# A change to a kernel

A Trainium2 kernel in raw Bass. Each change is traced through the code before it is run; then its result is given, and at the end why.

## The inputs

The reference program's inputs, by name, type and shape:

~~~text
x: float32 [16, 56, 128]
ctx_1024: float32 [16, 1500, 128]
mask_BxS2_bk0: bool [16, 1500]
mask_BxS_bk0: bool [16, 56]
g_xattn: float32 [2]
g_ffn: float32 [2]
L0_xattn_Wq: float32 [128, 1024]
L0_xattn_Wkv: float32 [128, 2048]
L0_xattn_Wout: float32 [1024, 128]
L0_xattn_bout: float32 [128]
L0_ffn_input_ids: int32 [2, 64]
L0_ffn_gate_w: float32 [16, 128]
L0_ffn_gate_b: float32 [16]
L0_ffn_w13: float32 [16, 128, 128]
L0_ffn_w2: float32 [16, 128, 64]
L0_ffn_w13_s: float32 [128, 128]
L0_ffn_w2_s: float32 [128, 64]
L1_xattn_Wq: float32 [128, 128]
L1_xattn_Wk: float32 [128, 128]
L1_xattn_Wv: float32 [128, 128]
L1_xattn_gru_wih: float32 [384, 128]
L1_xattn_gru_whh: float32 [384, 128]
L1_xattn_gru_bih: float32 [384]
L1_xattn_gru_bhh: float32 [384]
L1_xattn_slot_norm_w: float32 [128]
L1_xattn_input_norm_w: float32 [128]
L1_ffn_gate_w: float32 [128, 32]
L1_ffn_gate_b: float32 [32]
L1_ffn_w1: float32 [32, 128, 512]
L1_ffn_b1: float32 [32, 512]
L1_ffn_w2: float32 [32, 512, 128]
L1_ffn_b2: float32 [32, 128]
~~~

## The kernel

This version passes the check below. Parts that the changes do not touch are left out, as marked.

~~~python
from contextlib import ExitStack
import concourse.bass as bass
from concourse import mybir
F32 = mybir.dt.float32
BF16 = mybir.dt.bfloat16
I32 = mybir.dt.int32
U32 = mybir.dt.uint32
U8 = mybir.dt.uint8
ALU = mybir.AluOpType
ACT = mybir.ActivationFunctionType
AX = mybir.AxisListType
B, S, D, M = 16, 56, 128, 1500
T = B * S
HALF = T // 2
NT = T // 128
H, DH = 16, 64
QT = 128 // H
TILES = S // QT
BT = B * TILES
KB, KN = 4, M // 4
KP, KC = 125, 3
ITEMS = BT * KB
BIG = 1e30
NOTHING = BT
UNUSED = BT + 1
KEY_BUFS = 4
AHEAD = 2
E0, F0, TOP0, ROUTE = 16, 64, 4, 2.5
PAIRS = E0 // 2
PARTS = 96
CP, CC = 125, 12
GB = 8
GROUPS = B // GB
QB = GB // 2
# ... lines 35 to 39 left out
PHASES = 2 * ITERS
KW = 129
WIDE = 96
# ... lines 43 to 49 left out
def build_program(nc, t):
    with ExitStack() as ctx:
        def sb(name, shape, dt=F32):
            return ctx.enter_context(nc.sbuf_tensor(name, shape, dt))
# ... lines 54 to 56 left out
        ones = sb("ones", [128, 128])
        ones_b = sb("ones_b", [128, 128], BF16)
        ident = sb("ident", [128, 128])
        before = sb("before", [128, 128])
# ... lines 61 to 66 left out
        gates = sb("gates", [128, 4])
        bout = sb("bout", [128, 1])
        xT = sb("xT", [128, T])
        xln = sb("xln", [128, T])
        ln_tiles = sb("ln_tiles", [128, 3 * T])
        cen, sq, rstd = (ln_tiles[:, k * T:(k + 1) * T] for k in range(3))
# ... lines 73 to 75 left out
        MO = folded[:, H * 128:].rearrange("p (h j) -> p h j", h=H)
# ... lines 77 to 80 left out
        rms = sb("rms", [CP, B, CC])
        rkey = sb("rkey", [CP, B, CC])
        qm8 = sb("qm8", [BT, QT], U8)
        keepq = sb("keepq", [BT, QT])
        act_q = sb("act_q", [BT, 1])
        act_k = sb("act_k", [BT, KB])
        any_k = sb("any_k", [BT, 1])
        active = sb("active", [BT, KB])
        prefix = sb("prefix", [BT, KB])
        rowsum = sb("rowsum", [BT, 1])
        rank = sb("rank", [BT, KB])
        firstc = sb("firstc", [BT, KB])
        lastc = sb("lastc", [BT, KB])
# ... lines 94 to 102 stand in the diff
        m_before = sb("m_before", [128, 2])
        m_block = sb("m_block", [128, 2])
        m_minus = sb("m_minus", [128, 2])
        gate_bout = sb("gate_bout", [128, 1])
        gw0 = sb("gw0", [128, E0])
        gb0 = sb("gb0", [128, E0])
        ws = sb("ws", [128, 2 * F0])
        w2s = sb("w2s", [F0, 128])
        sc0 = sb("sc0", [128, NT, E0])
# ... lines 112 to 144 left out
        gidx = sb("gidx", [128, TOP1, NT], I32)
        sidx = sb("sidx", [128, TOP1, NT], I32)
# ... lines 147 to 152 left out
        work = sb("work", [128, 4 * CC * S + 7 * HALF])
# ... lines 154 to 156 left out
        def carve(n, where="region"):
            tile = {"region": region, "work": work, "early": early, "early_rest": early_rest}[where]
            used[where] += n
            assert used[where] <= tile.shape[1]
            return tile[:, used[where] - n:used[where]]
        tilesT = carve(H * (T + 2 * QT)).rearrange("p (h s) -> p h s", h=H)
# ... lines 163 to 168 left out
        item_bt = carve(ITEMS + AHEAD).bitcast(I32)
        item_blk = carve(ITEMS + AHEAD).bitcast(I32)
        item_dst = carve(ITEMS + AHEAD).bitcast(I32)
        mctx = [carve(CC * 128, "early") for _ in range(KEY_BUFS)]
        hot_r = [carve(ITEMS // 2, "early").bitcast(BF16) for _ in range(KB)]
        iota_r = carve(ITEMS, "early")
        km8 = carve(376, "early").bitcast(U8)
        key_sel = carve(B * B, "early")[:CP, :].rearrange("p (b j) -> p b j", b=B)
        keep_d = carve(BT * QT, "work")
        not_first = carve(ITEMS + AHEAD, "work")
        first_neg = carve(ITEMS + AHEAD, "work")
        rescale = carve(ITEMS + AHEAD, "early_rest")
        l_block = carve(ITEMS + AHEAD, "early_rest")
# ... lines 182 to 185 left out
        PT = carve(KC * 128, "work").rearrange("p (c r) -> p c r", c=KC)
# ... lines 187 to 194 left out
        combT = carve(T // 2, "early").bitcast(BF16)
        parts = carve(NT * PARTS // 2, "early").bitcast(BF16).rearrange("p (n r) -> p n r", n=NT)
        ident_b = carve(64, "early").bitcast(BF16)
        sg = [carve(HALF, "early") for _ in range(2)]
        hh = [carve(HALF, "early") for _ in range(2)]
# ... lines 200 to 202 left out
        A = [carve(CC * S, "work").rearrange("p (c s) -> p c s", c=CC) for _ in range(2)]
# ... lines 204 to 209 left out
        xtok = folded[:, 0:T].rearrange("p (n d) -> p n d", n=NT)
        rtok = folded[:, T:2 * T].rearrange("p (n d) -> p n d", n=NT)
        ysr = folded[:, 2 * T:2 * T + SLOTS].rearrange("p (n d) -> p n d", n=ST)
# ... lines 213 to 220 left out
        yg = early_w[:, 0:2, 0:T]
        ps = ctx.enter_context(nc.psum_tensor("ps", [128, 8, 512], F32))
# ... lines 223 to 240 left out
        gates_ok = sem("gates_ok")
# ... lines 242 to 250 left out
        x_new = sem("x_new")
# ... lines 252 to 262 left out
        rk_sd = sem("rk_sd")
        rk_ok = sem("rk_ok")
# ... lines 265 to 269 left out
        plan_hot = sem("plan_hot")
        plan_list = sem("plan_list")
        items_ok = sem("items_ok")
# ... lines 273 to 278 left out
        p_exp = sem("p_exp")
# ... lines 280 to 288 left out
        y_mm = sem("y_mm")
        pair_ok = sem("pair_ok")
        y_keep = sem("y_keep")
        keep_mm = sem("keep_mm")
# ... lines 293 to 351 left out
        ye_mm = sem("ye_mm")
        ye_ok = sem("ye_ok")
        yt_mm = sem("yt_mm")
        yt_ev = sem("yt_ev")
        out_s = sem("out_s")
        xe_dram = t["xe_scratch"]
        ys_dram = t["ys_scratch"]
        block = ctx.enter_context(nc.Block())
        def half(h):
# ... lines 361 to 366 stand in the diff
            for g in range(GROUPS):
                phase(g, 0, g * PHASES)
                with eng.Fori(0, ITERS - 1) as it:
                    for w in (1, 2):
                        phase(g, w, eng.snap(it * 2 + (g * PHASES + w)))
                phase(g, PHASES - 1, g * PHASES + PHASES - 1)
        def quad(g, k):
            return slice((g * 2 + k) * QS, (g * 2 + k + 1) * QS)
        def slot_rows_after(c):
# ... lines 376 to 383 left out
        def _(sp):
            sp.dma_start(xT[:, :], t["xT"]).then_inc(ld_x, 16)
            ctx_b = t["ctx"].rearrange("b (p c) d -> b p (c d)", p=CP)
            def load_batch(dst, b, done):
                for p0, p1 in ((0, 112), (112, CP)):
                    sp.dma_start(dst[p0:p1, :], ctx_b[bass.ds(b, 1), p0:p1, :].rearrange("a p c -> (a p) c")).then_inc(done, 16)
            load_batch(mctx[0], 0, ld_mctx[0])
            for dst, name in ((wqT, "wqT"), (wkT, "wkT")):
                sp.dma_start(dst, t[name]).then_inc(ld_attn, 16)
            load_batch(mctx[1], 1, ld_mctx[1])
            for dst, name in ((wvT, "wvT"), (wo, "wo")):
                sp.dma_start(dst, t[name]).then_inc(ld_attn, 16)
            for r in range(TILES):
                sp.dma_start(km8[r * B:(r + 1) * B, 0:M], t["kv_mask"]).then_inc(ld_mask, 16)
            sp.dma_start(qm8[:, :], t["q_mask"]).then_inc(ld_mask, 16)
            for k in range(2, KEY_BUFS):
                load_batch(mctx[k], k, ld_mctx[k])
            small = [(gates_in[:, 0:2], t["g_xattn"].to_broadcast([128, 2])),
                     (gates_in[:, 2:4], t["g_ffn"].to_broadcast([128, 2])),
                     (bout[:, :], t["bout"]), (gw0[:, :], t["gw0"]), (gb0[:, :], t["gb0"].to_broadcast([128, E0])),
# ... lines 404 to 407 left out
            assert len(small) == SMALL
            for dst, src in small:
                sp.dma_start(dst, src).then_inc(ld_small, 16)
            with sp.Fori(1, B // KEY_BUFS) as i:
                for k in range(KEY_BUFS):
                    sp.wait_ge(key_sq, i * KEY_BUFS + (k - KEY_BUFS + 1))
                    sp.wait_ge(key_add, i * KEY_BUFS + (k - KEY_BUFS + 1))
                    load_batch(mctx[k], i * KEY_BUFS + k, ld_mctx[k])
            sp.wait_ge(items_ok, 1)
            n = sp.value_load(item_n[0:1, 0:1], min_val=1, max_val=ITEMS)
            def load_item(j, k):
                blk = sp.value_load(item_blk[0:1, bass.ds(j, 1)], min_val=0, max_val=B * KB - 1)
                sp.wait_ge(s_mm, j + 1)
                sp.dma_start(ictxT[k], t["ctxT_blk"][bass.ds(blk, 1), :, :].rearrange("a p c -> (a p) c")).then_inc(ld_itemT[k], 16)
                sp.dma_start(mask_row[k][0:1, 0:KN], t["kv_blk"][bass.ds(blk, 1), :]).then_inc(ld_itemT[k], 16)
            with sp.Fori(0, (n + 1) // 2) as i:
                for k in range(2):
                    load_item(sp.snap(i * 2 + k), k)
# ... lines 426 to 432 stand in the diff
                        sp.wait_ge(u_mm, (g * PHASES - 2) * HB + 2 * s + 2)
                    for p0, p1 in ((0, 112), (112, CP)):
                        sp.dma_start(keys[p0:p1, s, :, 0:128],
                                     ctx_b[g * GB + s, p0:p1, :].rearrange("p (c d) -> p c d", c=CC)).then_inc(ld_keys[s], 16)
                    sp.dma_start(keysT[:, s, :], t["ctxT"][g * GB + s]).then_inc(ld_keys[s], 16)
            sp.wait_ge(u_mm, GROUPS * PHASES * HB)
            for e in range(0, E1 - EARLY, 4):
                sp.dma_start(late_w[:, e:e + 4, :], t["w12"][:, EARLY + e:EARLY + e + 4, :]).then_inc(ld_late[e // 4], 16)
            sp.wait_ge(st_xe, 16 * TOP1 * NT)
            for part, (j0, j1) in enumerate(((0, 8), (8, ST))):
                sp.dma_start(xe[:, j0:j1, :], xe_dram[j0 * 128:j1 * 128, :].rearrange("(n p) d -> p n d", p=128)).then_inc(ld_xe[part], 16)
            for c in range(YC):
                sp.wait_ge(yt_ev, c + 1)
                j0, j1 = 4 * c, min(4 * c + 4, ST)
                sp.dma_start(ys_dram[j0 * 128:j1 * 128, :].rearrange("(n p) d -> p n d", p=128), ysr[:, j0:j1, :]).then_inc(st_ys, 16)
            for j0, j1 in ((0, 4), (4, NT)):
                sp.wait_ge(out_s, 2 * j1)
                sp.dma_start(t["out"].rearrange("(n p) d -> p n d", p=128)[:, j0:j1, :], xtok[:, j0:j1, :]).then_inc(st_out, 16)
            sp.wait_ge(st_out, 32)
        @block.gpsimd
        def _(gp):
            gp.memset(mean_w[:, :], 1.0 / D).then_inc(const, 1)
            gp.memset(ones[:, :], 1.0).then_inc(const, 1)
# ... lines 456 to 461 left out
            gp.affine_select(out=ident[:, :], in_=ident[:, :], compare_op=ALU.not_equal, fill=1.0, base=0,
                             pattern=[[-1, 128]], channel_multiplier=1).then_inc(const, 1)
            gp.affine_select(out=before[:, :], in_=ones[:, :], compare_op=ALU.is_gt, fill=0.0, base=0,
                             pattern=[[1, 128]], channel_multiplier=-1).then_inc(const, 1)
            gp.affine_select(out=bstep[:, :], in_=ones[:BT, 0:TILES - 1], compare_op=ALU.is_ge, fill=0.0,
                             base=-B, pattern=[[-B, TILES - 1]], channel_multiplier=1).then_inc(const, 1)
            gp.affine_select(out=key_sel[:, :, :], in_=key_sel[:, :, :], compare_op=ALU.not_equal, fill=1.0 / M,
                             base=0, pattern=[[1, B], [-1, B]], channel_multiplier=0).then_inc(const, 1)
            gp.iota(iota_e[:, :], pattern=[[1, E1]], base=0, channel_multiplier=0,
                    allow_small_or_imprecise_dtypes=True).then_inc(const, 1)
            gp.iota(iota_r, pattern=[[1, ITEMS]], base=0, channel_multiplier=0,
                    allow_small_or_imprecise_dtypes=True).then_inc(const, 1)
            gp.iota(btidx[:, :], pattern=[[0, 1]], base=0, channel_multiplier=1,
                    allow_small_or_imprecise_dtypes=True).then_inc(const, 1)
            gp.iota(trash[:, :, :], pattern=[[NT * 128, TOP1], [128, NT]], base=TRASH, channel_multiplier=1,
# ... lines 477 to 487 left out
            gp.memset(tilesT[:, :, T:T + 2 * QT], 0.0).then_inc(const, 1)
# ... lines 489 to 492 left out
            with gp.Fori(0, B // KEY_BUFS) as i:
# ... lines 494 to 505 left out
            gp.wait_ge(items_ok, 1)
            gp.wait_ge(qa_ev, 2 * H)
            n = gp.value_load(item_n[0:1, 0:1], min_val=1, max_val=ITEMS)
            def item_queries(j, k, loads):
                bt = gp.value_load(item_bt[0:1, bass.ds(j, 1)], min_val=0, max_val=BT)
                gp.wait_ge(ld_itemT[k], loads)
                gp.wait_ge(s_mm, j + 1)
                gp.tensor_copy(Qk[k].rearrange("p (h q) -> p h q", h=H), tilesT[:, :, bass.ds(bt * QT, QT)])
                gp.tensor_scalar(mask_b[k][0:1, 0:KN], mask_row[k][0:1, 0:KN], -1.0, BIG, ALU.add, ALU.mult).then_inc(q_tile, 1)
            for k in range(AHEAD):
                item_queries(k, k, 32)
            with gp.Fori(0, (n + 1) // 2) as i:
                for k in range(2):
                    item_queries(gp.snap(i * 2 + (k + AHEAD)), k, i * 32 + 64)
            gp.tensor_copy(ident_b, ident[:, :]).then_inc(pair_ok, 1)
            gp.memset(parts, 0.0).then_inc(pair_ok, 1)
            gp.memset(pair_sel, 0.0).then_inc(pair_ok, 1)
            gp.wait_ge(pair_ok, 3)
            for r in range(0, PARTS, 32):
                rows = pair_sel[r:r + E0].rearrange("p e (a i) -> p e a i", a=2)
# ... lines 526 to 532 stand in the diff
                for s in range(GB):
                    if g:
                        gp.wait_ge(u_mm, (g * PHASES - 2) * HB + 2 * s + 2)
                    gp.tensor_copy(keys[:, s, :, 128:KW], rms[:, g * GB + s, :].unsqueeze(2)).then_inc(key_col, 1)
            def slot_squares(u, k):
                gp.wait_ge(sl_ok, u + 1)
                gp.tensor_tensor(sq1, slots_x[:, k, :], slots_x[:, k, :], ALU.mult).then_inc(q_sq, 1)
            key_rms(0)
            gp.wait_ge(x_new, 4)
# ... lines 542 to 555 left out
            for k in range(TOP1):
                for j in range(NT):
                    gp.indirect_dma_start(xe_dram, bass.IndirectOffsetOnAxis(ap=sidx[:, k, j:j + 1].bitcast(U32), axis=0),
                                          xtok[:, j, :], None).then_inc(st_xe, 16)
            gp.wait_ge(st_ys, 16 * YC)
            for j in range(NT):
                for k in range(TOP1):
                    gp.indirect_dma_start(yg[:, k, j * 128:(j + 1) * 128], None, ys_dram,
                                          bass.IndirectOffsetOnAxis(ap=gidx[:, k, j:j + 1].bitcast(U32), axis=0)).then_inc(ld_yg[j // 2], 16)
        @block.scalar
        def _(act):
            def ln(k):
                for h in range(2):
                    act.wait_ge(ln_cent, 2 * k + h + 1)
                    act.activation(sq[:, half(h)], cen[:, half(h)], ACT.Square).then_inc(ln_sq, 1)
# ... lines 571 to 581 left out
            for f in range(2):
                for q in range(4):
                    act.wait_ge(fold_mm, 4 * f + q + 1)
                    dst = (G, MO)[f].rearrange("p (m a) j -> p a m j", a=2)[:, q % 2, 4 * (q // 2):4 * (q // 2) + 4, :]
                    act.activation(dst, ps[:, 4 + q, :].rearrange("p (m j) -> p m j", m=4), ACT.Copy, scale=(DH ** -0.5 if f == 0 else 1.0)).then_inc(fold_ev, 1)
            def head_queries(b):
                for h in range(2):
                    act.wait_ge(qa_mm, b * 2 + (h + 1))
                    act.copy(tilesT[:, bass.ds(b, 1), half(h)], ps[:, h, 0:HALF].unsqueeze(1)).then_inc(qa_ev, 1)
            with act.Fori(0, B // KEY_BUFS - 1) as i:
# ... lines 592 to 599 left out
            act.activation(gates[:, :], gates_in[:, :], ACT.Tanh).then_inc(gates_ok, 1)
            def probabilities(j, k):
                act.wait_ge(m_neg, j + 1)
                act.activation(rescale[:, bass.ds(j, 1)], m_before[:, k:k + 1], ACT.Exp, bias=m_minus[:, k:k + 1])
                act.activation(P[k], ps[:, k, 0:KN], ACT.Exp, bias=m_minus[:, k:k + 1],
                               accum_out=l_block[:, bass.ds(j, 1)]).then_inc(p_exp, 1)
            def keep_result(j):
                dst = act.value_load(item_dst[0:1, bass.ds(j, 1)], min_val=0, max_val=UNUSED)
                act.wait_ge(ot_mm, j + 1)
                act.copy(tilesT[:, :, bass.ds(dst * QT, QT)], ps[:, 4, 0:128].rearrange("p (h q) -> p h q", h=H)).then_inc(ot_ev, 1)
            def load_rows(j, k):
                blk = act.value_load(item_blk[0:1, bass.ds(j, 1)], min_val=0, max_val=B * KB - 1)
                act.dma_start(ictx[k][:KP, :, :], t["ctx_blk"][bass.ds(blk, 1), :, :].rearrange("a (p c) d -> (a p) c d", c=KC)).then_inc(ld_item[k], 16)
            act.wait_ge(items_ok, 1)
            n = act.value_load(item_n[0:1, 0:1], min_val=1, max_val=ITEMS)
            load_rows(0, 0)
            for k in range(AHEAD):
                probabilities(k, k)
            with act.Fori(0, (n + 1) // 2) as i:
                for k in range(2):
# ... lines 620 to 624 left out
                    probabilities(j + AHEAD, k)
# ... lines 626 to 628 left out
            act.activation(rms[:, :, :], sumsq[:, :, :], ACT.Sqrt, bias=eps_rms[:CP, :], scale=1.0 / D).then_inc(rk_sd, 1)
# ... lines 630 to 632 left out
            for j in range(2 * (PAIRS + 1)):
# ... lines 634 to 637 left out
                act.activation(sg[j % 2][:p, :], ps[:p, 2 * (j % 2), 0:HALF], ACT.Silu).then_inc(e0_act, 1)
# ... lines 639 to 642 left out
            def exponentials(g, k, u, m):
# ... lines 644 to 647 left out
                for c in range(CH):
                    q = h * CH + c
                    i = act.activation(A[a][:CP, q, :], ps[:CP, 2 + 2 * a + h, c * S:(c + 1) * S], ACT.Exp,
                                       bias=nb[:, a, q:q + 1], scale=rkey[:, b, q:q + 1], accum_out=sm[:, a, q:q + 1])
# ... lines 652 to 714 left out
        def _(v):
            def ln(k):
                for h in range(2):
                    v.wait_ge(ln_mean, 2 * k + h + 1)
                    v.tensor_tensor(cen[:, half(h)], xT[:, half(h)], ps[:, h, 0:HALF], ALU.subtract).then_inc(ln_cent, 1)
                v.wait_ge(ln_sd, k + 1)
                v.reciprocal(ln_s[:, :], ln_s[:, :]).then_inc(ln_rec, 1)
                v.wait_ge(ln_rec, k + 1)
                diag = rstd.rearrange("p (n d) -> p n d", n=NT)
# ... lines 724 to 726 left out
                for h in range(2):
                    v.wait_ge(ln_bc, 2 * k + h + 1)
                    v.tensor_tensor(xln[:, half(h)], cen[:, half(h)], ps[:, h, 0:HALF], ALU.mult).then_inc(ln_out, 1)
            def chain(signal):
                count = [0]
                def step(ins, wait=True):
                    count[0] += 1
                    ins.then_inc(signal, 1)
                    if wait:
                        v.wait_ge(signal, count[0])
                step.count = count
                return step
            v.sem_inc(key_ss, 2)
            v.sem_inc(key_sum, 2)
            v.sem_inc(key_add3, 1)
            v.sem_inc(s_mm, 2)
            v.sem_inc(o_mm, 2)
            v.sem_inc(on_ok, 1)
            v.sem_inc(ot_ev, 1)
# ... lines 746 to 748 left out
            def key_squares(b, k):
                v.wait_ge(key_sq, b + 1)
                v.tensor_reduce(sumsq[:, bass.ds(b, 1), :], msq[k][:CP, :].rearrange("p (a c d) -> p a c d", a=1, d=D),
# ... lines 752 to 754 left out
            step = chain(plan)
            v.wait_ge(ld_mask, 16 * (TILES + 1))
            step(v.tensor_copy(keepq[:, :], qm8[:, :]))
            step(v.tensor_reduce(act_q[:, :], keepq[:, :], AX.X, ALU.max))
            step(v.tensor_reduce(act_k[:, :], km8[:BT, 0:M].rearrange("p (k m) -> p k m", k=KB), AX.X, ALU.max))
# ... lines 760 to 763 left out
            for b in range(1, KB):
                step(v.tensor_tensor(prefix[:, b:b + 1], prefix[:, b - 1:b], active[:, b - 1:b], ALU.add))
            v.tensor_reduce(rowsum[:, :], active[:, :], AX.X, ALU.add).then_inc(plan_rs, 1)
            for b in (2, 3):
                key_squares(b, b % 2)
            step(v.tensor_scalar(firstc[:, :], prefix[:, :], 0.0, None, ALU.is_equal))
            step(v.tensor_tensor(firstc[:, :], firstc[:, :], active[:, :], ALU.mult))
            step(v.tensor_tensor(lastc[:, :], prefix[:, :], active[:, :], ALU.add))
            v.wait_ge(plan_rs, 1)
            step(v.tensor_scalar(lastc[:, :], lastc[:, :], rowsum[:, 0:1], None, ALU.is_equal))
            step(v.tensor_tensor(lastc[:, :], lastc[:, :], active[:, :], ALU.mult))
            step(v.tensor_reduce(bidx[:, :], bstep[:, :], AX.X, ALU.add))
# ... lines 776 to 781 stand in the diff
                step(v.tensor_scalar(lists_w[:, b, 0:1], btidx[:, :], -float(NOTHING), None, ALU.add), wait=False)
                step(v.tensor_scalar(lists_w[:, b, 2:3], btidx[:, :], -float(UNUSED), lastc[:, b:b + 1], ALU.add, ALU.mult))
            assert step.count[0] == PLAN_LISTS
            key_squares(4, 0)
            v.wait_ge(plan_rank, 2)
            step(v.tensor_scalar(rank[:, :], prefix[:, :], ps[:BT, 2, 0:1], None, ALU.add))
            for b in range(KB):
                v.tensor_scalar(hot_r[b][:BT, :], iota_r[:BT, :], rank[:, b:b + 1], active[:, b:b + 1],
                                ALU.is_equal, ALU.mult).then_inc(plan_hot, 1)
            key_squares(5, 1)
            v.tensor_tensor(keep_d[:BT, :].rearrange("p (b t q) -> p t b q", t=TILES, q=QT),
                            bcast(ident[:BT, 0:BT].rearrange("p (t b) -> p t b", t=TILES), QT),
                            keepq[:, :].unsqueeze(1).unsqueeze(1).to_broadcast([BT, TILES, B, QT]), ALU.mult).then_inc(plan_hot, 1)
            key_squares(6, 0)
            v.wait_ge(fold_ev, 8)
            v.tensor_reduce(MS[:, :], MO.rearrange("p h j -> p j h"), AX.X, ALU.add).then_inc(fold_sum, 1)
            for b in (7, 8):
                key_squares(b, b % 2)
            v.wait_ge(plan_list, 1)
            step(v.tensor_scalar(item_bt[0:1, 0:ITEMS], ps[0:1, 4, 0:ITEMS], float(NOTHING), None, ALU.add))
            step(v.tensor_scalar(item_dst[0:1, 1:ITEMS + 1], ps[0:1, 2, 8:8 + ITEMS], float(UNUSED), None, ALU.add))
# ... lines 803 to 809 stand in the diff
                    key_squares(v.snap(i * 2 + k), k)
            v.wait_ge(key_sum, B + 2)
            v.tensor_reduce(mean_rows[:, :], ps[:B, 3, 0:CC // 4 * 128].rearrange("p (c d) -> p d c", d=D), AX.X, ALU.add).then_inc(mean_ev, 1)
            def block_maximum(j, k):
                v.wait_ge(s_mm, j + 3)
                v.scalar_tensor_tensor(m_before[:, k:k + 1], m_run[:, :], not_first[:, bass.ds(j, 1)],
                                       first_neg[:, bass.ds(j, 1)], ALU.mult, ALU.add).then_inc(m_prev, 1)
                v.tensor_reduce(m_block[:, k:k + 1], ps[:, k, 0:KN], AX.X, ALU.max).then_inc(s_max, 1)
                v.wait_ge(m_prev, j + 1)
# ... lines 819 to 822 left out
            def accumulate(j):
                v.wait_ge(p_exp, j + 1)
                v.scalar_tensor_tensor(l_run[:, :], l_run[:, :], rescale[:, bass.ds(j, 1)], l_block[:, bass.ds(j, 1)],
                                       ALU.mult, ALU.add).then_inc(l_ok, 1)
                v.wait_ge(l_ok, j + 1)
                v.reciprocal(l_inv[:, :], l_run[:, :]).then_inc(rl_ok, 1)
                v.wait_ge(o_mm, j + 3)
                v.scalar_tensor_tensor(acc, acc, rescale[:, bass.ds(j, 1)], ps[:, 3, 0:128],
                                       ALU.mult, ALU.add).then_inc(acc_ok, 1)
                v.wait_ge(acc_ok, j + 1)
                v.wait_ge(rl_ok, j + 1)
                v.tensor_scalar(On, acc, l_inv[:, :], None, ALU.mult).then_inc(on_ok, 1)
            v.wait_ge(ld_small, 16 * SMALL)
            v.tensor_scalar(hb[:, :], bih[:, :], 0.5, None, ALU.mult).then_inc(hb_ok, 1)
# ... lines 837 to 842 stand in the diff
            with v.Fori(0, (n + 1) // 2) as i:
                for k in range(2):
# ... lines 845 to 872 stand in the diff
            step(v.tensor_tensor(bi0[:, :, :], sc0[:, :, :], over_tiles(gb0[:, :]), ALU.add))
            for j in range(NT):
                step(v.max(top8[:, j, :], bi0[:, j, :]), wait=j == NT - 1)
            for j in range(NT):
                step(v.max_index(idx8[:, j, :], top8[:, j, :], bi0[:, j, :]), wait=j == NT - 1)
            step(v.tensor_copy(idxf[:, :, :], idx8[:, :, :]))
            step(v.tensor_tensor(msk[:, :, :], over_tiles(iota_e[:, 0:E0]), bcast(idxf[:, :, 0], E0), ALU.is_equal))
            for k in range(1, TOP0):
                step(v.tensor_tensor(hot[:, :, :], over_tiles(iota_e[:, 0:E0]), bcast(idxf[:, :, k], E0), ALU.is_equal))
                step(v.tensor_tensor(msk[:, :, :], msk[:, :, :], hot[:, :, :], ALU.add))
            step(v.tensor_tensor(msk[:, :, :], msk[:, :, :], sc0[:, :, :], ALU.mult))
            step(v.tensor_reduce(den[:, :], msk[:, :, :], AX.X, ALU.add))
            step(v.reciprocal(den[:, :], den[:, :]))
            step(v.tensor_scalar(den[:, :], den[:, :], ROUTE, None, ALU.mult))
            step(v.tensor_tensor(msk[:, :, :], msk[:, :, :], bcast(den[:, :], E0), ALU.mult))
            v.wait_ge(pair_ok, 6)
            for r in range(0, PARTS, 32):
                step(v.tensor_copy(parts[:, :, r:r + E0], msk[:, :, :]))
# ... lines 891 to 896 stand in the diff
            for j in range(2 * (PAIRS + 1)):
                p = 128 if j // 2 < PAIRS else F0
                v.wait_ge(e0_act, j + 1)
                if j >= 2:
                    v.wait_ge(e0_y, j - 1)
                v.tensor_tensor(hh[j % 2][:p, :], sg[j % 2][:p, :], ps[:p, 2 * (j % 2) + 1, 0:HALF], ALU.mult).then_inc(e0_up, 1)
                v.wait_ge(e0_up, j + 1)
                if j // 2 < PAIRS:
                    v.wait_ge(e0_share, j + 1)
                    v.tensor_tensor(hh[j % 2], hh[j % 2], ps[:, 6 + j % 2, 0:HALF], ALU.mult).then_inc(e0_h, 1)
            v.wait_ge(e0_y, 2 * (PAIRS + 1))
            for h in range(2):
                v.scalar_tensor_tensor(xT[:, half(h)], ps[:, 4 + h, 0:HALF], gates[:, 2:3], xT[:, half(h)],
                                       ALU.mult, ALU.add).then_inc(x_new, 1)
            v.wait_ge(x_new, 4)
            ln(2)
            v.wait_ge(rk_ok, 1)
            v.wait_ge(ln_out, 6)
            v.wait_ge(hb_ok, 3)
            def maxima(g, k, u, m):
# ... lines 917 to 922 left out
                v.scalar_tensor_tensor(nb[:, a, c], mx[:, a, c], -1.0, rkey[:, b, c], ALU.mult, ALU.mult).then_inc(a_neg, 1)
            def attention(g, k, u, m):
# ... lines 925 to 927 left out
                v.reciprocal(rs[:, a, c], sm[:, a, c]).then_inc(a_rec, 1)
                v.wait_ge(a_rec, n + 1)
                v.tensor_tensor(rs[:, a, c], rs[:, a, c], rkey[:, b, c], ALU.mult).then_inc(a_w, 1)
                v.wait_ge(a_w, n + 1)
                v.tensor_tensor(A[a][:CP, c, :], A[a][:CP, c, :], bcast(rs[:, a, c], S), ALU.mult).then_inc(a_att, 1)
            def update(u, s):
# ... lines 934 to 937 left out
                v.reciprocal(zr[:, a, :], zr[:, a, :]).then_inc(z_rec, 1)
# ... lines 939 to 957 left out
            def finish(v_, g, k):
                gru_slots_new(v_, k, tmp).then_inc(gru_last, 1)
                v.wait_ge(gru_last, g * 2 + k + 1)
                v.scalar_tensor_tensor(xT[:, quad(g, k)], tmp, gates[:, 1:2], xT[:, quad(g, k)], ALU.mult, ALU.add).then_inc(x_new, 1)
            def slot_norm(u, k):
                v.wait_ge(q_sd, u + 1)
                v.reciprocal(rstd1, rstd1).then_inc(q_rec, 1)
# ... lines 965 to 1010 left out
            last = GROUPS * PHASES - 1
            update(last, QB - 1)
            gru_inputs(last)
            gru_candidate(last)
            finish(last, GROUPS - 1, 1)
            v.wait_ge(x_new, 4 + 2 * GROUPS)
            ln(3)
            step = chain(rt1)
# ... lines 1019 to 1025 left out
            step(v.reciprocal(r2[:, :], r2[:, :]))
            step(v.tensor_tensor(pr, pr, bcast(r2[:, :], E1), ALU.mult))
            for j in range(NT):
                step(v.max(top8[:, j, :], pr[:, j, :]), wait=j == NT - 1)
            for j in range(NT):
                step(v.max_index(idx8[:, j, :], top8[:, j, :], pr[:, j, :]), wait=j == NT - 1)
# ... lines 1032 to 1040 left out
            step(v.tensor_scalar(valid[:, :, :], posk[:, :, :], float(CAP), None, ALU.is_lt))
            for k in range(TOP1):
                step(v.scalar_tensor_tensor(posk[:, k, :], idxf[:, :, k], float(CAP), posk[:, k, :], ALU.mult, ALU.add))
# ... lines 1044 to 1049 left out
            step(v.reciprocal(r1[:, :], r1[:, :]))
            v.wait_ge(slot_ok, 2)
            for k in range(TOP1):
                step(v.scalar_tensor_tensor(wk[:, k, :], top8[:, :, k], gates[:, 3:4], r1[:, :], ALU.mult, ALU.mult))
# ... lines 1054 to 1075 left out
        def _(pe):
            def ln(k):
                for h in range(2):
                    if k:
                        pe.wait_ge(x_new, 4 + 2 * GROUPS if k == 3 else 2 * k - 1 + h)
                    pe.matmul(ps[:, h, 0:HALF], mean_w[:, :], xT[:, half(h)], start=True, stop=True).then_inc(ln_mean, 1)
                for j in range(NT):
                    pe.wait_ge(ln_sq, 2 * k + (1 if (j + 1) * 128 <= HALF else 2))
                    mm = pe.matmul(ps[:, 2, j:j + 1], sq[:, j * 128:(j + 1) * 128], mean_w[:, 0:1], start=True, stop=True)
                mm.then_inc(ln_var, 1)
                for h in range(2):
                    pe.wait_ge(ln_diag, 2 * k + h + 1)
                    pe.wait_ge(ln_cent, 2 * k + 2)
                    pe.matmul(ps[:, h, 0:HALF], ones[:, :], rstd[:, half(h)], start=True, stop=True).then_inc(ln_bc, 1)
# ... lines 1090 to 1093 left out
            for f, (left, right) in enumerate(((wqT, wkT), (wvT, wo))):
                for q in range(4):
# ... lines 1096 to 1098 left out
                    for m in range(4):
                        pair = 4 * (q // 2) + m
                        mm = pe.matmul(ps[:, 4 + q, m * 128:(m + 1) * 128], left[r0:r0 + DH, pair, :],
                                       right[r0:r0 + DH, pair, :], start=True, stop=True)
                    mm.then_inc(fold_mm, 1)
            pe.wait_ge(fold_ev, 8)
            pe.wait_ge(ln_out, 2)
            for b in range(B):
                pe.wait_ge(key_add3, b + 2)
                pe.matmul(ps[:B, 3, 0:CC // 4 * 128], key_sel[:, b, :], padd[b % 2][:CP, :],
                          start=(b == 0), stop=(b == B - 1), skip_group_check=True).then_inc(key_sum, 1)
                for h in range(2):
                    if b:
                        pe.wait_ge(qa_ev, 2 * b - 1 + h)
                    pe.matmul(ps[:, h, 0:HALF], G[:, b, :], xln[:, half(h)], start=True, stop=True).then_inc(qa_mm, 1)
                if b == 3:
                    pe.wait_ge(plan_rs, 1)
                    pe.matmul(ps[:BT, 2, 0:1], before[:BT, 0:BT], rowsum[:, :], start=True, stop=True).then_inc(plan_rank, 1)
                    pe.matmul(ps[0:1, 2, 1:2], ones[:BT, 0:1], rowsum[:, :], start=True, stop=True).then_inc(plan_rank, 1)
# ... lines 1118 to 1131 stand in the diff
                pe.matmul(ps[:, k, 0:KN], Qk[k], ictxT[k], start=True, stop=False)
                pe.matmul(ps[:, k, 0:KN], ones_b[0:1, :], mask_b[k][0:1, 0:KN], start=False, stop=True).then_inc(s_mm, 1)
            def transpose_result(j):
                pe.wait_ge(on_ok, j + 1)
                pe.wait_ge(ot_ev, j + 1)
                pe.matmul(ps[:, 4, 0:128], On, ident[:, :], start=True, stop=True).then_inc(ot_mm, 1)
            n = pe.value_load(item_n[0:1, 0:1], min_val=1, max_val=ITEMS)
            for k in range(AHEAD):
                item_scores(k, k, 32)
            with pe.Fori(0, (n + 1) // 2) as i:
                for k in range(2):
                    j = pe.snap(i * 2 + k)
                    pe.wait_ge(p_exp, j + 1)
                    for c in range(KC):
                        mm = pe.transpose(ps[:KP, 2, c * 128:(c + 1) * 128],
                                          P[k].rearrange("p (m c) -> p c m", c=KC)[:, c, :], ident[:, :])
                    mm.then_inc(pt_mm, 1)
                    item_scores(j + AHEAD, k, i * 32 + 64)
                    transpose_result(j)
                    pe.wait_ge(pt_ev, j + 1)
                    pe.wait_ge(ld_item[k], i * 16 + 16)
                    for c in range(KC):
                        mm = pe.matmul(ps[:, 3, 0:128], PT[:KP, c, :], ictx[k][:KP, c, :], start=(c == 0), stop=(c == KC - 1))
                    mm.then_inc(o_mm, 1)
            last = pe.snap((n + 1) // 2 * 2)
# ... lines 1157 to 1174 stand in the diff
            pe.wait_ge(ld_small, 16 * SMALL)
            pe.wait_ge(ln_out, 4)
            for j in range(NT):
                mm = pe.matmul(ps[:, 4, j * E0:(j + 1) * E0], xln[:, j * 128:(j + 1) * 128], gw0[:, :], start=True, stop=True)
            mm.then_inc(lg0_mm, 1)
            def hidden(j):
                pair, h = divmod(j, 2)
                p = 128 if pair < PAIRS else F0
                if j >= 2:
                    pe.wait_ge(e0_up, j - 1)
                for g in range(2):
                    w = w13[:, g, pair * 2 * F0:(pair + 1) * 2 * F0] if pair < PAIRS else ws[:, g * F0:(g + 1) * F0]
                    mm = pe.matmul(ps[:p, 2 * (j % 2) + g, 0:HALF], w, xln[:, half(h)], start=True, stop=True)
                mm.then_inc(e0_mm, 1)
            def shares(j):
                pair, h = divmod(j, 2)
                if pair < PAIRS:
                    if j >= 2:
                        pe.wait_ge(e0_h, j - 1)
                    pe.matmul(ps[:, 6 + j % 2, 0:HALF], pair_sel[:PARTS, pair, :], combT[:PARTS, half(h)],
# ... lines 1195 to 1199 left out
            for j in range(NT):
                c = j * 128
                for c0, c1 in ((c, min(c + 128, max(c, HALF))), (max(c, min(HALF, c + 128)), c + 128)):
                    if c1 > c0:
                        mm = pe.matmul(ps[:PARTS, 6 + c0 // HALF, c0 % HALF:c0 % HALF + c1 - c0],
                                       parts[:, j, :], ident_b[:, c0 - c:c1 - c], start=True, stop=True)
            mm.then_inc(combT_mm, 1)
            pe.wait_ge(combT_ok, 2)
            shares(0)
            def down(j):
# ... lines 1210 to 1215 left out
                pe.matmul(ps[:, 4 + h, 0:HALF], w, x, start=(pair == 0), stop=(pair == PAIRS),
                          skip_group_check=True).then_inc(e0_y, 1)
            last = 2 * (PAIRS + 1)
            for j in range(last):
                if j + 1 < last:
# ... lines 1221 to 1229 left out
            def scores(g, k, u, m):
# ... lines 1231 to 1235 left out
                for c in range(CH):
                    mm = pe.matmul(ps[:CP, 2 + 2 * a + h, c * S:c * S + WIDE],
                                   keysT[:, k * QB + s, :].rearrange("p (m c) -> p c m", c=CC)[:, h * CH + c, :],
                                   qT[:, k, s * S:s * S + WIDE], start=True, stop=True)
                mm.then_inc(a_mm, 1)
            def update(g, k, u, m):
# ... lines 1242 to 1247 left out
                for c in range(h * CH, (h + 1) * CH):
                    mm = pe.matmul(ps[:S, 6 + a, 0:KW], A[a][:CP, c, :], keys[:, k * QB + s, c, :],
                                   start=(c == 0), stop=(c == CC - 1), skip_group_check=True)
                mm.then_inc(u_mm, 1)
            def gru_start(v_, k):
# ... lines 1253 to 1259 left out
                for s in range(QB):
                    mm = pe.matmul(ps[:, 1, s * S:(s + 1) * S], UnN[:S, s, :], ident[:S, 0:S], start=True, stop=True)
                mm.then_inc(ut_mm, 1)
# ... lines 1263 to 1301 left out
            for j in range(NT):
                mm = pe.matmul(ps[:, 0, j * E1:(j + 1) * E1], xln[:, j * 128:(j + 1) * 128], gw1[:, :], start=True, stop=True)
            mm.then_inc(lg1_mm, 1)
            for c in range(4):
                src = (xln, xT)[c // 2]
                j0, j1 = ((0, 4), (4, NT))[c % 2]
                for j in range(j0, j1):
                    mm = pe.transpose(ps[:, 4 + c, (j - j0) * 128:(j - j0 + 1) * 128], src[:, j * 128:(j + 1) * 128], ident[:, :])
                mm.then_inc(tok_mm, 1)
            pe.wait_ge(rt1_hot, 1)
            for j in range(NT):
                for i in range(j + 1):
                    mm = pe.matmul(ps[:, 1, j * E1:(j + 1) * E1], before_b[:, :] if i == j else ones_b[:, :],
                                   ohb[:, i, :], start=(i == 0), stop=(i == j))
            mm.then_inc(pos_mm, 1)
            pe.wait_ge(tok_ev, 4)
            def expert_rows(c):
# ... lines 1319 to 1321 left out
                for j in range(4 * c, min(4 * c + 4, ST)):
                    mm = pe.transpose(ps[:, 4 + c % 2, j % 4 * 128:(j % 4 + 1) * 128], xe[:, j, :], ident[:, :])
                mm.then_inc(xe_mm, 1)
# ... lines 1325 to 1328 left out
            def hidden(e):
# ... lines 1330 to 1337 left out
                for c in range(FC):
                    mm = pe.matmul(ps[:, e % 2, c * CAP:c * CAP + WIDE], weights(e)[:, c * 128:(c + 1) * 128],
                                   xeT[:, e * CAP:e * CAP + WIDE], start=True, stop=True)
                mm.then_inc(h_mm, 1)
            def result(e):
# ... lines 1343 to 1346 left out
                for c in range(FC):
                    mm = pe.matmul(ps[:, 2 + g % 2, e % 4 * CAP:e % 4 * CAP + WIDE], weights(e)[:, F1 + c * 128:F1 + (c + 1) * 128],
                                   hT[e % 2][:, c * CAP:c * CAP + WIDE], start=(c == 0), stop=(c == FC - 1))
                mm.then_inc(ye_mm, 1)
            def slot_rows(c):
# ... lines 1352 to 1354 left out
                for j in range(4 * c, min(4 * c + 4, ST)):
                    mm = pe.transpose(ps[:, 6 + c % 2, j % 4 * 128:(j % 4 + 1) * 128], ysT[:, j * 128:(j + 1) * 128], ident[:, :])
                mm.then_inc(yt_mm, 1)
# ... lines 1358 to 1364 left out
                for c in range(2, YC):
                    if expert_rows_after(c) == e:
                        expert_rows(c)
                for c in range(YC):
                    if slot_rows_after(c) + 1 == e:
                        slot_rows(c)
            for c in range(YC):
                if slot_rows_after(c) + 1 >= E1:
# ... lines 1373 to 1379 stand in the diff
    from concourse import mybir as _mybir
    from concourse.bass_utils import run_bass_kernel_spmd as _run
    a = {k: np.asarray(v) for k, v in inputs.items()}
    def heads(w):
        return w.T.reshape(H // 2, 2 * DH, D).transpose(1, 0, 2)
    ctx = a["ctx_1024"]
    wkv = a["L0_xattn_Wkv"]
    w13 = a["L0_ffn_w13"]
    arrays = {
        "xT": a["x"].reshape(T, D).T,
        "ctx": ctx,
        "ctxT": ctx.transpose(0, 2, 1),
        "ctx_blk": ctx.reshape(B * KB, KN, D),
        "ctxT_blk": ctx.reshape(B * KB, KN, D).transpose(0, 2, 1),
        "kv_mask": a["mask_BxS2_bk0"],
        "kv_blk": a["mask_BxS2_bk0"].reshape(B * KB, KN),
        "q_mask": a["mask_BxS_bk0"].reshape(B, TILES, QT).transpose(1, 0, 2).reshape(BT, QT),
# ... lines 1397 to 1400 left out
        "bout": a["L0_xattn_bout"].reshape(D, 1),
        "g_xattn": a["g_xattn"].reshape(1, 2),
        "g_ffn": a["g_ffn"].reshape(1, 2),
        "gw0": a["L0_ffn_gate_w"].T,
# ... lines 1405 to 1407 left out
        "ws": a["L0_ffn_w13_s"].T,
        "w2s": a["L0_ffn_w2_s"].T,
# ... lines 1410 to 1412 left out
        "wih": a["L1_xattn_gru_wih"].T,
        "whh": a["L1_xattn_gru_whh"].T,
        "bih": a["L1_xattn_gru_bih"].reshape(3, D).T,
        "bhh": a["L1_xattn_gru_bhh"].reshape(3, D).T,
# ... lines 1417 to 1421 left out
        "b2T": a["L1_ffn_b2"].T,
# ... lines 1423 to 1425 left out
    arrays = {k: np.ascontiguousarray(v) for k, v in arrays.items()}
    nc = _bacc.Bacc("TRN2", target_bir_lowering=False, num_devices=1)
    tensors = {k: nc.dram_tensor(f"in_{k}", v.shape, U8 if v.dtype == bool else _mybir.dt.from_np(v.dtype),
                                 kind="ExternalInput").ap()
               for k, v in arrays.items()}
    tensors["xe_scratch"] = nc.dram_tensor("xe_scratch", (SLOTS + TOP1 * T, D), _mybir.dt.float32).ap()
    tensors["ys_scratch"] = nc.dram_tensor("ys_scratch", (SLOTS, D), _mybir.dt.float32).ap()
    tensors["out"] = nc.dram_tensor("out_x", (T, D), _mybir.dt.float32, kind="ExternalOutput").ap()
    build_program(nc, tensors)
    r = _run(nc, [{f"in_{k}": v for k, v in arrays.items()}], core_ids=[0])
    return r.results[0]["out_x"].reshape(B, S, D)
~~~

## The check

Each version is built for the chip and then run in the instruction-level simulator with its race detector on. The run must end, and the outputs must be finite and agree with the reference within bounds. A version can fail by a data race, a semaphore race, a deadlock, NaN or inf, wrong values, a read of memory that it has not written, or a refusal by the build. The simulator fills memory that was never written with NaN and refuses most reads of bytes that still belong to an earlier tile.

## Change 1, to the kernel above

~~~diff
--- before.py
+++ after.py
@@ -94,9 +94,9 @@
         bstep = sb("bstep", [BT, TILES - 1])
         bidx = sb("bidx", [BT, 1])
         btidx = sb("btidx", [BT, 1])
-        lists_w = sb("lists_w", [BT, KB, 3], BF16)
+        lists_w = sb("lists_w", [BT, KB, 4], BF16)
         first_w = sb("first_w", [BT, KB, 128], BF16)
-        item_n = sb("item_n", [1, 1], I32)
+        item_n = sb("item_n", [1, 2], I32)
         m_run = sb("m_run", [128, 1])
         l_run = sb("l_run", [128, 1])
         l_inv = sb("l_inv", [128, 1])
@@ -361,6 +361,9 @@
             return slice(h * HALF, (h + 1) * HALF)
         def bcast(ap, n):
             return ap.unsqueeze(len(ap.shape)).to_broadcast([*ap.shape, n])
+        def by_tile(ap):
+            return ap.rearrange("p (b t q) -> p t b q", t=TILES, q=QT)
+        y_banks = ps[:, 5:7, :].rearrange("p k c -> p (k c)")
         def over_tiles(ap):
             return ap.unsqueeze(1).to_broadcast([ap.shape[0], NT, ap.shape[1]])
         def phases(eng, phase):
@@ -426,7 +429,7 @@
             for k in range(AHEAD):
                 load_item(sp.snap((n + 1) // 2 * 2 + k), k)
             sp.wait_ge(ld_item[0], (n + 1) // 2 * 16 + 16)
-            sp.wait_ge(y_mm, 2)
+            sp.wait_ge(x_new, 2)
             for g in range(GROUPS):
                 for s in range(GB):
                     if g:
@@ -526,7 +529,7 @@
                 gp.affine_select(out=rows, in_=rows, compare_op=ALU.not_equal, fill=1.0, base=0,
                                  pattern=[[-2, PAIRS], [-1, 2], [0, F0]], channel_multiplier=1).then_inc(pair_ok, 1)
             gp.wait_ge(pair_ok, 6)
-            gp.wait_ge(y_mm, 2)
+            gp.wait_ge(x_new, 2)
             gp.memset(qT_all, 0.0).then_inc(q_pad, 1)
             gp.wait_ge(rk_sd, 1)
             def key_rms(g):
@@ -776,6 +779,7 @@
             step(v.scalar_tensor_tensor(btidx[:, :], bidx[:, :], -float(B), btidx[:, :], ALU.mult, ALU.add))
             for b in range(KB):
                 step(v.tensor_scalar(lists_w[:, b, 1:2], btidx[:, :], float(KB), float(b), ALU.mult, ALU.add), wait=False)
+                step(v.tensor_scalar(lists_w[:, b, 3:4], bidx[:, :], -1.0, float(TILES), ALU.mult, ALU.add), wait=False)
                 step(v.tensor_copy(first_w[:, b, :], firstc[:, b:b + 1].to_broadcast([BT, 128])), wait=False)
             step(v.scalar_tensor_tensor(btidx[:, :], btidx[:, :], float(TILES), bidx[:, :], ALU.mult, ALU.add))
             for b in range(KB):
@@ -803,7 +807,7 @@
             step(v.tensor_copy(item_blk[0:1, 0:ITEMS], ps[0:1, 5, 0:ITEMS]))
             step(v.tensor_scalar(not_first[:, 0:ITEMS], ps[:, 6, 0:ITEMS], -1.0, 1.0, ALU.mult, ALU.add))
             step(v.tensor_scalar(first_neg[:, 0:ITEMS], ps[:, 6, 0:ITEMS], -BIG, None, ALU.mult))
-            v.tensor_scalar(item_n[:, :], ps[0:1, 2, 1:2], 1.0, None, ALU.max).then_inc(items_ok, 1)
+            v.tensor_scalar(item_n[:, :], ps[0:1, 2, 1:3], 1.0, None, ALU.max).then_inc(items_ok, 1)
             key_squares(9, 1)
             with v.Fori(5, B // 2) as i:
                 for k in range(2):
@@ -837,6 +841,14 @@
             v.wait_ge(hb_ok, 1)
             v.scalar_tensor_tensor(hb[:, :], bhh[:, :], 0.5, hb[:, :], ALU.mult, ALU.add).then_inc(hb_ok, 1)
             v.tensor_scalar(wkey_s[:, :], wkey[:, :], float(D) ** -0.5, None, ALU.mult).then_inc(hb_ok, 1)
+            keep, base, part = cen, sq, rstd
+            v.wait_ge(gates_ok, 1)
+            v.wait_ge(keep_mm, 1)
+            step = chain(y_keep)
+            step(v.tensor_tensor(gate_bout[:, :], bout[:, :], gates[:, 0:1], ALU.mult), wait=False)
+            for h in range(2):
+                step(v.tensor_scalar(keep[:, half(h)], ps[:, 5 + h, 0:HALF], gates[:, 0:1], None, ALU.mult), wait=(h == 1))
+            step(v.tensor_scalar(base, keep, -1.0, gates[:, 0:1], ALU.mult, ALU.add), wait=False)
             n = v.value_load(item_n[0:1, 0:1], min_val=1, max_val=ITEMS)
             for k in range(AHEAD):
                 block_maximum(k, k)
@@ -845,28 +857,25 @@
                     j = v.snap(i * 2 + k)
                     block_maximum(j + AHEAD, k)
                     accumulate(j)
-            keep, base, part = cen, sq, rstd
             v.wait_ge(mean_mm, 1)
             v.tensor_copy(meanT[:, :], ps[:, 7, 0:B]).then_inc(mean_ev, 1)
-            v.wait_ge(gates_ok, 1)
-            step = chain(y_keep)
-            step(v.tensor_tensor(gate_bout[:, :], bout[:, :], gates[:, 0:1], ALU.mult), wait=False)
-            v.wait_ge(keep_mm, 1)
-            for h in range(2):
-                step(v.tensor_scalar(keep[:, half(h)], ps[:, h, 0:HALF], gates[:, 0:1], None, ALU.mult), wait=(h == 1))
-            step(v.tensor_scalar(base, keep, -1.0, gates[:, 0:1], ALU.mult, ALU.add))
             base3 = base.rearrange("p (b s) -> p b s", b=B)
             v.wait_ge(ymean_mm, 1)
             step(v.tensor_copy(ymean[:, :], ps[:, 7, 0:B]))
             step(v.tensor_tensor(base3, base3, bcast(ymean[:, :], S), ALU.mult))
-            step(v.scalar_tensor_tensor(base, base, gate_bout[:, :], xT[:, :], ALU.add, ALU.add))
-            v.wait_ge(rk_sd, 1)
-            v.reciprocal(rkey[:, :, :], rms[:, :, :]).then_inc(rk_ok, 1)
-            for h in range(2):
-                v.wait_ge(y_mm, h + 1)
-                step(v.tensor_tensor(part[:, half(h)], ps[:, 5 + h, 0:HALF], keep[:, half(h)], ALU.mult))
-                v.tensor_tensor(xT[:, half(h)], part[:, half(h)], base[:, half(h)], ALU.add).then_inc(x_new, 1)
-            v.wait_ge(x_new, 2)
+            step(v.scalar_tensor_tensor(xT[:, :], base, gate_bout[:, :], xT[:, :], ALU.add, ALU.add))
+            assert step.count[0] == Y_KEEP + 3
+            tiles = v.value_load(item_n[0:1, 1:2], min_val=1, max_val=TILES)
+            with v.Fori(0, tiles) as i:
+                tile = bass.ds(TILES - 1 - i, 1)
+                y = y_banks[:, bass.ds(i * B * QT, B * QT)].rearrange("p (t b q) -> p t b q", t=1, b=B)
+                v.wait_ge(y_mm, i + 1)
+                v.tensor_tensor(by_tile(part)[:, tile, :, :], y, by_tile(keep)[:, tile, :, :], ALU.mult).then_inc(y_keep, 1)
+                v.wait_ge(y_keep, i * 2 + (Y_KEEP + 4))
+                v.tensor_tensor(by_tile(xT[:, :])[:, tile, :, :], by_tile(xT[:, :])[:, tile, :, :],
+                                by_tile(part)[:, tile, :, :], ALU.add).then_inc(y_keep, 1)
+            v.wait_ge(y_keep, tiles * 2 + (Y_KEEP + 3))
+            v.sem_inc(x_new, 2)
             ln(1)
             step = chain(rt0)
             v.wait_ge(sc0_ok, 1)
@@ -891,6 +900,8 @@
                 if r + 32 < PARTS:
                     step(v.tensor_tensor(msk[:, :, :], msk[:, :, :], parts[:, :, r:r + E0], ALU.subtract))
             v.sem_inc(comb_ok, 1)
+            v.wait_ge(rk_sd, 1)
+            v.reciprocal(rkey[:, :, :], rms[:, :, :]).then_inc(rk_ok, 1)
             v.wait_ge(combT_mm, 1)
             for h in range(2):
                 v.tensor_copy(combT[:PARTS, half(h)], ps[:PARTS, 6 + h, 0:HALF]).then_inc(combT_ok, 1)
@@ -1118,14 +1129,21 @@
                 if b == 6:
                     pe.wait_ge(plan_hot, KB)
                     pe.wait_ge(plan, PLAN_LISTS)
-                    for bank, col, left in ((4, 0, lambda b: lists_w[:, b, 0:1]), (5, 0, lambda b: lists_w[:, b, 1:2]),
-                                            (2, 8, lambda b: lists_w[:, b, 2:3]), (6, 0, lambda b: first_w[:, b, :])):
+                    for bank, col, items, left in ((4, 0, ITEMS, lambda b: lists_w[:, b, 0:1]),
+                                                   (5, 0, ITEMS, lambda b: lists_w[:, b, 1:2]),
+                                                   (2, 8, ITEMS, lambda b: lists_w[:, b, 2:3]),
+                                                   (2, 2, 1, lambda b: lists_w[:, b, 3:4]),
+                                                   (6, 0, ITEMS, lambda b: first_w[:, b, :])):
                         rows = 128 if bank == 6 else 1
                         for blk in range(KB):
-                            mm = pe.matmul(ps[:rows, bank, col:col + ITEMS], left(blk), hot_r[blk][:BT, :],
+                            mm = pe.matmul(ps[:rows, bank, col:col + items], left(blk), hot_r[blk][:BT, 0:items],
                                            start=(blk == 0), stop=(blk == KB - 1))
                     mm.then_inc(plan_list, 1)
             pe.wait_ge(items_ok, 1)
+            pe.wait_ge(plan_hot, KB + 1)
+            for h in range(2):
+                mm = pe.matmul(ps[:, 5 + h, 0:HALF], ones[:BT, :], keep_d[:BT, half(h)], start=True, stop=True)
+            mm.then_inc(keep_mm, 1)
             def item_scores(j, k, loads):
                 pe.wait_ge(ld_itemT[k], loads)
                 pe.wait_ge(q_tile, j + 1)
@@ -1157,18 +1175,15 @@
             transpose_result(last)
             pe.wait_ge(mean_ev, 1)
             pe.matmul(ps[:, 7, 0:B], mean_rows[:, :], ident[:B, 0:B], start=True, stop=True).then_inc(mean_mm, 1)
-            pe.wait_ge(plan_hot, KB + 1)
-            pe.wait_ge(p_exp, last + AHEAD)
-            for h in range(2):
-                mm = pe.matmul(ps[:, h, 0:HALF], ones[:BT, :], keep_d[:BT, half(h)], start=True, stop=True)
-            mm.then_inc(keep_mm, 1)
             pe.wait_ge(fold_sum, 1)
             pe.wait_ge(mean_ev, 2)
             pe.matmul(ps[:, 7, 0:B], MS[:, :], meanT[:, :], start=True, stop=True).then_inc(ymean_mm, 1)
             pe.wait_ge(ot_ev, last + 2)
-            for h in range(2):
+            pe.wait_ge(y_keep, Y_KEEP)
+            with pe.Fori(0, pe.value_load(item_n[0:1, 1:2], min_val=1, max_val=TILES)) as i:
                 for head in range(H):
-                    mm = pe.matmul(ps[:, 5 + h, 0:HALF], MO[:, head, :], tilesT[:, head, half(h)],
+                    mm = pe.matmul(y_banks[:, bass.ds(i * B * QT, B * QT)], MO[:, head, :],
+                                   by_tile(tilesT[:, head, 0:T])[:, bass.ds(TILES - 1 - i, 1), :, :],
                                    start=(head == 0), stop=(head == H - 1))
                 mm.then_inc(y_mm, 1)
             ln(1)
@@ -1373,7 +1388,8 @@
                     slot_rows(c)
 SMALL = 20
 CONSTS = 27
-PLAN_LISTS = 34
+PLAN_LISTS = 38
+Y_KEEP = 4
 def kernel(**inputs):
     import numpy as np
     import concourse.bacc as _bacc
~~~

### Trace

1. Hunks in order.
   - `lists_w` grows to 4 columns and `item_n` to `[1, 2]`.
   - `by_tile` and `y_banks` (banks 5 and 6 as 1024 columns) are added.
   - The sp and gp waits `y_mm, 2` become `x_new, 2`.
   - Column 3 of `lists_w` is written; `item_n` is written from `ps[0:1, 2, 1:3]`.
   - The keep/base computation moves before the item loop on v and reads banks 5/6.
   - A v loop over `tiles` reads `y_banks` and updates `xT`, counting on `y_keep`; `x_new` is raised by `sem_inc`.
   - `rkey` moves after the routing.
   - PE adds a one-column list in bank 2, moves keep_mm into banks 5/6, and computes y in a loop of 128-column tiles.
   - `PLAN_LISTS` becomes 38; `Y_KEEP = 4` is new.

2. Constants. QT = 8, TILES = 7, BT = 112, B*QT = 128. The added step runs KB = 4 times, so 34 + 4 = 38 meets the assert. `wait=False` is safe here: each write goes to a separate column, and the next waiting step covers the total.

3. Is the tile count right? `bstep` holds 1 where p - 16 - 16i >= 0, so `bidx` = p // 16 = t. Column 3 is 7 - t, exact in bf16. `hot_r[blk][:BT, 0:1]` selects the item of rank 0, whose row is the first active one in p order, hence the smallest t. If that is t = 2, the count is 5 and the loop visits 6, 5, 4, 3, 2. Tiles below it hold no item. With no items the `max` with 1 gives one tile. The lines making `active` are partly left out, but rows with unmasked queries were already its basis.

4. Bank 2. The new group writes column 2 after the groups in columns 8 onward have closed. `start` clears bits, not data, so columns 1 and 8 onward survive. The vector engine read `rank` from column 0 before `plan_hot` reached KB, and PE waits for that. Both columns of `item_n` are read after `plan_list`. Nothing is unwritten.

5. keep_mm in banks 5/6. PE first executes `pe.wait_ge(items_ok, 1)`. The reads of bank 5 (`item_blk`) and bank 6 (`not_first`, `first_neg`) are steps waited for before that increment. `keep_d` was produced before the lists were read and `pe.wait_ge(plan_hot, KB + 1)` names it. The printed item loop uses banks 0 to 4 only, so the early placement does not meet it.

6. Could the moved v block hang? It waits for `gates_ok` and `keep_mm` before `block_maximum`. PE issues keep_mm before any `item_scores`; ACT issues gates before `probabilities`. Neither producer needs a block maximum. `bout` is covered by `ld_small`. The aliases `cen` and `sq` belong to ln(0), whose readers finished before PE passed `ln_out, 2` and later raised `plan_list`. No cycle is visible.

7. `y_keep` values. gate_bout 1, keep halves 2 and 3 (waited), base 4. PE waits for 4, after both reads of banks 5/6. Later ymean 5, base3 6, xT 7, matching `Y_KEEP + 3`. Trip 0: multiply makes 8, wait 0*2 + 8; add makes 9. Trip 1: 10, wait 10. Trip 6: 20, wait 12 + 8 = 20, then 21. The exit wait is 7*2 + 7 = 21. Balanced for any `tiles`.

8. `x_new`. The block that raised it per half is gone; `v.sem_inc(x_new, 2)` follows the exit wait, so `xT` has landed. PE ln(1) waits 1 and 2, sp and gp wait 2, and the later total of 4 stands. The reads of `part` are finished before ln(1) rewrites `rstd`. The `rkey` move keeps its `rk_sd` wait, and its printed `rk_ok` waiter comes later on v.

9. Addresses in the y loop. `tilesT` columns are b*56 + t*8 + q and `by_tile` picks 16 runs of 8 at one t, while the output is 128 contiguous columns. Trips 0 to 3 fill bank 5 at columns 0, 128, 256, 384; trips 4 to 6 fill bank 6. No matmul straddles a bank. The multiply has one PSUM input, legal on VectorE. The dynamic 4-D `rhs` against a 2-D output has equal counts, and nothing printed refuses it.

10. Who orders PE trip i + 1 against v trip i? PE runs `matmul(y_banks[:, bass.ds(i * B * QT, B * QT)] ...)` sixteen times, increments `y_mm`, and goes to the next trip with no wait in the loop. On v, `v.wait_ge(y_mm, i + 1)` releases the read of columns 0 to 127 of bank 5 once `y_mm` is 1. PE trip 1 is then writing columns 128 to 255 of the same bank 5, on all 128 partitions. Columns are disjoint, so no value is overwritten.

11. Does disjointness close it? The Trainium skill's PSUM page says a TensorE write and a VectorE read in one bank and quadrant collide even at disjoint columns, and that the guard must be by bank. The removed code put half 0 in bank 5 and half 1 in bank 6, with `y_mm` rising only when a whole bank was done. In the new loop trips 0/1, 1/2 and 2/3 share bank 5, trips 4/5 and 5/6 share bank 6. `pe.wait_ge(y_keep, Y_KEEP)` stands before the loop and covers only the keep reads. No semaphore from v returns to PE inside it. Trip 3 to 4 changes bank, though v may lag and still read bank 5.

12. Does the overlap need more than one tile? Yes. With `tiles` = 1 no later trip exists, but masks with active queries before the last eight positions give more. Elsewhere the code waits bankwise, for instance `v.wait_ge(plan_rank, 2)` before reading only column 0 of bank 2.

13. Weighing. Counts, values and lifetimes close. The one open pair is the PE write of y tile i + 1 against the v read of tile i in bank 5 or 6, unordered on every run with several tiles. The forecast is a PSUM bank conflict; the remaining doubt is whether the detector judges by bank or by bytes, since by bytes everything is ordered.

Verdict before the run: it fails with a data race (chance of passing: 36 in 100).

### Result

The version failed with a data race.

~~~text
PsumBankConflict: PSUM bank conflict (core 0): DVE READ(ps) and the earlier PE WRITE(ps) both use PSUM bank 5, partitions 0-31, and nothing orders them: the earlier instruction is PE instruction #330 and engine DVE is only synchronized with PE instructions through #318.
Prior Instruction I-4485 :  PE Matmult out=[dt.float32@ps_set:R[PE_tmp_4406][[4096, 128], [1, 128]]] in=[dt.float32@region_set:R[PE_tmp_4483][[24576, 128], [56, 16], [1, 8]], dt.float32@folded_set+3456:[[4096, 128], [1, 128]]] start_tensor_calc=False stop_tensor_calc=False tile_size=(128, 128) tile_position=(0, 0) 
Current Instruction I-2415 : DVE TensorTensor out=[dt.float32@ln_tiles_set:R[DVE_tmp_2440][[2688, 128], [56, 16], [1, 8]]] in=[dt.float32@ps_set:R[DVE_tmp_2424][[4096, 128], [1, 128]], dt.float32@ln_tiles_set:R[DVE_tmp_2434][[2688, 128], [56, 16], [1, 8]]] op=AluOpType.mult  update:S[y_keep]++1
~~~

## Trying a fix

Step 11 found it: DVE's multiply I-2415 reads bank 5 while PE #330, a head matmul of a later trip, writes there. DVE is synchronized only through #318. One `y_mm` wait for all `tiles`, before the multiplies, covers both banks without signals back to PE.

~~~diff
--- before.py
+++ after.py
@@ -867,8 +867,8 @@
             assert step.count[0] == Y_KEEP + 3
             tiles = v.value_load(item_n[0:1, 1:2], min_val=1, max_val=TILES)
+            v.wait_ge(y_mm, tiles)
             with v.Fori(0, tiles) as i:
                 tile = bass.ds(TILES - 1 - i, 1)
                 y = y_banks[:, bass.ds(i * B * QT, B * QT)].rearrange("p (t b q) -> p t b q", t=1, b=B)
-                v.wait_ge(y_mm, i + 1)
                 v.tensor_tensor(by_tile(part)[:, tile, :, :], y, by_tile(keep)[:, tile, :, :], ALU.mult).then_inc(y_keep, 1)
                 v.wait_ge(y_keep, i * 2 + (Y_KEEP + 4))
~~~

PE raises `y_mm` once per trip, so the wait for `tiles` passes only after its last write to banks 5 and 6. PE needs only `y_keep` 4 and earlier signals, so no cycle forms. The `y_keep` sums stay unchanged, and later writes to those banks wait for `x_new`. The doubt that remains is a second fault behind this one, perhaps in the moved `rkey` or a left-out line. Chance of passing: 83 in 100.

The patched version passed the check.

One wait for `tiles` orders every PE write of the y loop to banks 5 and 6 before the first DVE read of a y tile, and the pass agrees. That cures the fault but orders more than needed: even with tiles in both banks, no multiply overlaps a later matmul, whereas the old halves allowed PE to fill bank 6 while DVE read bank 5. The loop over `tiles` stays. The patched version was not run on a chip.

## Why change 1 failed

Deciding rule: accesses of two engines to PSUM must be ordered by bank and quadrant, not by address. The Trainium skill's PSUM page states it, and the check enforces it by bank and partitions.

Before the change, each half had its own bank, and `y_mm` rose only when that bank was done. `v.wait_ge(y_mm, h + 1)` therefore covered every write to the bank about to be read.

A chip is exposed too: the PSUM page measures TensorE writes against VectorE reads on one bank and quadrant, disjoint columns included, as `PSUM_COLLISION` with mostly wrong reads. This kernel was not run there.

The trace in hindsight. Steps 10 and 11 decided it: no wait inside the PE loop, and disjoint columns do not separate a bank. Steps 2, 7 and 9 hold on a recount: 34 + 4 = 38; four tiles in bank 5, three in bank 6; `y_keep` 8 on trip 0, 20 on trip 6, 21 at the exit. The result settles the doubt in step 13: the detector judges by bank, not by bytes. Step 3 rested partly on left-out lines that make `active`; the patched version leaves that count alone, and its pass shows no fault from it on the test's masks. No second fault appeared.

To carry over. When one accumulator read is split into a loop of smaller tiles with a one-way semaphore, check which bank the next trip writes while the reader is still on the last one. When two engines use disjoint columns of one PSUM bank in the same quadrant, their accesses need ordering or separate banks.
